# Four group-normalised residual layers, among them attention and deformable sampling

A Trainium2 kernel in raw Bass, and a series of changes to it. Each change is traced through the code, then its result is given.

The kernel keeps `x` in SBUF and runs four residual layers over it, each engine following its own program and meeting the others only through semaphores. In `layer2`, the attention layer, the tensor engine's `largest` writes a first pass of scores into ring banks 0 to 2, the vector engine reduces each head's maxima into `mx`, and `turn_maxima` transposes them into a ring bank. The scalar engine's `take_maxima` negates them, the gpsimd engine splits them into two bfloat16 parts, and DMAs put these into rows of `q_st`, so that the second pass, `scores`, in ring banks 3 to 5, has the maxima subtracted. `exponents`, `context`, `normalize` and `project` then form the softmax average and its projection. The tensor, vector and scalar engines walk the same `ROWS`, with `largest` running `LAG` steps ahead of `scores`, and `bank_free` holds back a write to a first-pass bank until its previous content has been read.

## The inputs

The reference program's inputs, by name, type and shape:

~~~text
x: float32 [16, 64, 16, 16]
L0_conv_pre_w: float32 [64, 64]
L0_conv_pre_b: float32 [64]
L0_conv_pre_gn_g: float32 [64]
L0_conv_pre_gn_b: float32 [64]
L0_conv_sp_w1: float32 [64, 16]
L0_conv_sp_b1: float32 [16]
L0_conv_sp_w2: float32 [16, 16]
L0_conv_sp_b2: float32 [16]
L0_conv_alpha_w: float32 [16, 24]
L0_conv_alpha_b: float32 [24]
L0_conv_mu_w: float32 [16, 24]
L0_conv_mu_b: float32 [24]
L0_conv_sigma_w: float32 [16, 24]
L0_conv_sigma_b: float32 [24]
L0_conv_mix_w: float32 [16, 24]
L0_conv_mix_b: float32 [24]
L0_conv_gate_w: float32 [16, 4]
L0_conv_gate_b: float32 [4]
L0_conv_post_w: float32 [64, 64]
L0_conv_post_b: float32 [64]
L0_conv_post_gn_g: float32 [64]
L0_conv_post_gn_b: float32 [64]
L1_conv_W_in: float32 [296, 64]
L1_conv_conv_w: float32 [160, 1, 3, 3]
L1_conv_conv_b: float32 [160]
L1_conv_dt_bias: float32 [8]
L1_conv_A_log: float32 [8]
L1_conv_D: float32 [8]
L1_conv_ln_g: float32 [128]
L1_conv_ln_b: float32 [128]
L1_conv_W_out: float32 [64, 128]
L2_conv_Wq: float32 [64, 64]
L2_conv_bq: float32 [64]
L2_conv_Wk: float32 [64, 64]
L2_conv_bk: float32 [64]
L2_conv_Wv: float32 [64, 64]
L2_conv_bv: float32 [64]
L2_conv_Wo: float32 [64, 64]
L2_conv_bo: float32 [64]
L3_conv_weight: float32 [64, 64, 3, 3]
L3_conv_bias: float32 [64]
L3_conv_off_w: float32 [18, 64, 3, 3]
L3_conv_off_b: float32 [18]
L3_conv_mask_w: float32 [9, 64, 3, 3]
L3_conv_mask_b: float32 [9]
~~~

## The kernel

This version passes the check below. Parts that the changes do not touch are left out, as marked.

~~~python
from contextlib import ExitStack
import numpy as np
import concourse.bass as bass
from concourse import mybir
F32 = mybir.dt.float32
BF16 = mybir.dt.bfloat16
ALU = mybir.AluOpType
ACT = mybir.ActivationFunctionType
AX = mybir.AxisListType
B, C, H, W = 16, 64, 16, 16
N = H * W
P = 128
NP = B // 2
EPS = 1e-5
G0, NB, S0 = 4, 6, 16
NPAR = 4 * NB + 1
DI, NH1, HD1, DS1 = 128, 8, 16, 16
HP, WP = H + 2, W + 2
W3 = 3
NH2, HD2 = 8, 8
NQ = B // 4
WEIGHED = (2, 3, 4, 5, 6, 7)
ONES_PAIR = 1.0019378662109375
def ds(start, size):
    return bass.ds(start, size)
def from_turn(n, first):
    return not isinstance(n, int) or n >= first
class Memory:
    semaphores = None
    def __init__(self, nc, name):
        self.nc, self.name, self.ctx = nc, name, ExitStack()
    def __enter__(self):
        self.ctx.__enter__()
        return self
    def __exit__(self, *a):
        return self.ctx.__exit__(*a)
    def sb(self, name, shape, dt=F32):
        return self.ctx.enter_context(self.nc.sbuf_tensor(f"{self.name}_{name}", shape, dt))
    def ps(self, name, shape, dt=F32):
        return self.ctx.enter_context(self.nc.psum_tensor(f"{self.name}_{name}", shape, dt))
    def sem(self, name):
        return Memory.semaphores.enter_context(self.nc.semaphore(f"{self.name}_{name}"))
    def sems(self, names):
        return [self.sem(n) for n in names.split()]
class Steps:
    def __init__(self, eng, sem, n=0):
        self.eng, self.sem, self.n = eng, sem, n
    def __call__(self, ins):
        ins.then_inc(self.sem, 1)
        self.n += 1
        self.eng.wait_ge(self.sem, self.n)
    def free(self, ins):
        ins.then_inc(self.sem, 1)
        self.n += 1
    def settle(self):
        self.eng.wait_ge(self.sem, self.n)
class NormSignals:
    def __init__(self, mem):
        self.own, self.stats_ready, self.mean_ready, self.sp_ready, self.spread_ready, self.var_ready, self.sd_ready = (
            mem.sems("norm_own norm_stats norm_mean norm_sp norm_spread norm_var norm_sd"))
        self.norms = self.own_steps = 0
        self.x_bn, self.x_stats = mem.sb("x_bn", [P, NP, 6]), mem.sem("x_stats")
# ... lines 63 to 105 left out
    def tensor(self, pe):
        on, turn = self.signals, self.turn
        pe.wait_ge(on.stats_ready, turn)
        pe.matmul(self.mean, self.avg[:], self.mv[:, :, 0], start=True, stop=True).then_inc(on.mean_ready, 1)
        pe.wait_ge(on.sp_ready, turn)
        pe.matmul(self.spread, self.avg[:], self.var[:], start=True, stop=True).then_inc(on.spread_ready, 1)
    def scalar(self, act):
        on, turn = self.signals, self.turn
        act.wait_ge(on.var_ready, turn)
        act.activation(self.sd[:], self.sp[:], ACT.Sqrt).then_inc(on.sd_ready, 1)
# ... lines 116 to 130 left out
    def load(self, sp, layers):
        for layer in layers:
            for dst, src in self.loads[layer]:
                sp.dma_start(dst, src).then_inc(self.loaded[layer], 16)
    def wait(self, eng, layer):
        eng.wait_ge(self.loaded[layer], 16 * len(self.loads[layer]))
    def named(self, names):
        return [self.tile[n] for n in names.split()]
def layer0(nc, ins, signals, weights, x, avg2, stacks):
    with Memory(nc, "L0") as m:
# ... lines 141 to 162 left out
        with nc.Block() as block:
# ... lines 164 to 179 left out
            def _(sp):
                sp.dma_start(avg2[:], ins["avg2"]).then_inc(avg_in, 16)
                for h in range(2):
                    half = slice(4 * h, 4 * h + 4)
                    sp.dma_start(x[:, half], ins["x"].rearrange("(n e) c h w -> (e c) n (h w)", e=2)[:, half]).then_inc(x_in[h], 16)
                weights.load(sp, range(4))
            @block.vector
            def _(dve):
# ... lines 188 to 195 left out
                def y1_pair(p):
                    if p % 2 == 0:
                        dve.wait_ge(y1_ready, p // 2 + 1)
                    return y1[:, p, :]
# ... lines 200 to 234 left out
                with dve.Fori(0, NP // 2) as i:
                    for q in range(2):
# ... lines 237 to 241 left out
                        dve.wait_ge(poly_ready, NB * k + NB)
                        dve.wait_ge(e_ready, k + 1)
                        dve.wait_ge(t_used, k + 1)
                        dve.tensor_tensor(t[:, q], poly[:, q], ex[:, q], ALU.mult).then_inc(t_ready, 1)
                def y2_pair(p):
                    dve.wait_ge(t_used, (p | 1) + 3)
                    return y2[:, p, :]
# ... lines 249 to 285 left out
            def _(act):
# ... lines 287 to 292 left out
                act.wait_ge(s1_ready, 1)
                act.activation(h1[:], s1, ACT.Gelu_apprx_tanh, scale=1.0 / N, bias=b_s1[0:32, :]).then_inc(h1_ready, 1)
                act.wait_ge(s2_ready, 1)
                act.activation(h2[:], s2, ACT.Gelu_apprx_tanh, bias=b_s2[:]).then_inc(h2_ready, 1)
                act.wait_ge(exp_in, 1)
                act.activation(ealpha[:], alpha[:], ACT.Exp).then_inc(exp_out, 1)
                act.activation(esigma[:], sigma[:], ACT.Exp).then_inc(exp_out, 1)
                act.activation(mix[:], par[:, :, 3 * NB:4 * NB], ACT.Exp, scale=-1.0).then_inc(exp_out, 1)
                act.activation(gate[:], par[:, :, NPAR - 1], ACT.Exp, scale=-1.0).then_inc(exp_out, 1)
                act.wait_ge(exp_out, 4)
                act.activation(lnsigma[:], esigma[:], ACT.Ln, bias=1.0).then_inc(exp_out, 1)
                with act.Fori(0, NP // 4) as i:
                    for turn in range(4):
# ... lines 306 to 310 left out
                        act.wait_ge(uu_ready, NB * (k + 1))
                        act.activation(ex[:, q], uu[:, q], ACT.Exp, scale=-1.0).then_inc(e_ready, 1)
                gn_2.scalar(act)
                act.wait_ge(norm2_ready, 1)
# ... lines 315 to 317 left out
def pad_stack(pool, edge_ready, xpad, stack):
    pool.memset(xpad[:], 0.0).then_inc(edge_ready, 1)
    pool.wait_ge(edge_ready, 1)
    pool.memset(stack[C:P, :, H * WP + WP:HP * WP], 0.0).then_inc(edge_ready, 1)
# ... lines 322 to 328 left out
def image(stack, b, n=1):
    return stack[:, ds(b, n), :].rearrange("p n (r c) -> p n r c", c=WP)
def tap(stack, b, g, n=1):
    r, c = (0, g) if g < 3 else (2, g - 3)
    return image(stack, b, n)[:, :, r:r + H, c:c + W]
class Stacks:
    def __init__(self, m):
        self.k_st, self.q_st = m.sb("k_st", [P, NQ, 4, 2, 2, N], BF16), m.sb("q_st", [P, NQ, 4, 2, 2, N], BF16)
        self.filled = m.sem("filled")
    def fill_q(self, pool, g):
        pool.memset(self.q_st[:, g].rearrange("p a b c n -> p (a b c n)").bitcast(F32), 0.0).then_inc(self.filled, 1)
    def fill_k(self, pool, g):
        pool.memset(self.k_st[:, g].rearrange("p a b c n -> p (a b c n)").bitcast(F32), ONES_PAIR).then_inc(self.filled, 1)
def layer1(nc, ins, signals, weights, x, avg2):
    with Memory(nc, "L1") as m:
# ... lines 344 to 364 left out
        with nc.Block() as block:
            @block.sync
            def _(sp):
                sp.wait_ge(edge_ready, 2)
                send_stack(sp, 0, xpad_ready, stack_in, xpad, stack)
            @block.gpsimd
            def _(pool):
                pad_stack(pool, edge_ready, xpad, stack)
                pool.wait_ge(edge_ready, 2)
                pool.memset(b_t[:], 0.0).then_inc(edge_ready, 1)
            @block.vector
            def _(dve):
# ... lines 377 to 404 left out
                def over_deviation(q):
                    dve.wait_ge(sd_ready, q + 1)
                    dve.reciprocal(sd[:], sd[:]).then_inc(scaled, 1)
                    dve.wait_ge(scaled, 2 * q + 1)
                    dve.tensor_tensor(sd[:], o[:], sd[:], ALU.mult).then_inc(scaled, 1)
                    dve.wait_ge(scaled, 2 * q + 2)
                def add(q):
                    x_quad = x[:, ds(2 * q, 2), :]
                    dve.scalar_tensor_tensor(out=x_quad, in0=sd[:], scalar=b_out[:], in1=x_quad, op0=ALU.add, op1=ALU.add).then_inc(added, 1)
                    dve.wait_ge(added, q + 1)
                    for h in range(2):
                        dve.bn_stats(signals.x_bn[:, ds(2 * q + h, 1), :].rearrange("p i s -> p (i s)"),
                                     x[:, ds(2 * q + h, 1), :].rearrange("p i s -> p (i s)")).then_inc(signals.x_stats, 1)
                def quad(q, first=False, last=False):
                    dve.tensor_copy(b_t[:, :, :, DS1:2 * DS1].rearrange("p h j k -> p (h j) k"),
                                    bt_all[:, ds(q, 1)].rearrange("p q h j k -> p (q h j) k")).then_inc(bt_copied, 1)
# ... lines 421 to 441 left out
                    dve.tensor_copy(o[:], k_ps[:]).then_inc(o_copied, 1)
                    if not first and not last:
                        add(q - 1)
                    dve.wait_ge(var_ready, q + 1)
                    dve.tensor_scalar(var[:], t_y[:, 0:2, :], EPS, None, ALU.add).then_inc(o_copied, 1)
                    if last:
                        add(q - 1)
                quad(0, first=True)
                with dve.Fori(1, NQ - 1) as q:
                    quad(q)
# ... lines 452 to 455 left out
            def _(act):
# ... lines 457 to 459 left out
                weights.wait(act, 1)
                act.activation(a_exp[:], vec[:, 6:7], ACT.Exp).then_inc(act_own, 1)
                act.wait_ge(dt_v, 1)
                act.activation(dt_e[:], dt_e[:], ACT.Exp).then_inc(dt_exp, 1)
                act.wait_ge(dt_exp, 1)
                act.wait_ge(act_own, 1)
# ... lines 466 to 468 left out
                def deviation(q):
                    act.wait_ge(o_copied, 2 * q + 4)
                    act.activation(sd[:], var[:], ACT.Sqrt).then_inc(sd_ready, 1)
                def quad(q, first):
                    act.wait_ge(conv_ready, 2 * q + 1)
                    act.wait_ge(y_ready, 2 * q + 2)
                    act.activation(xs[:], xs_ps[:], ACT.Silu, bias=vec[:, 0:1]).then_inc(acts_ready, 1)
                    act.wait_ge(conv_ready, 2 * q + 2)
                    act.activation(zs[:], z_ps[:], ACT.Silu).then_inc(acts_ready, 1)
                    if not first:
                        deviation(q - 1)
                    act.wait_ge(cen_y, q + 1)
# ... lines 481 to 487 left out
            def _(pe):
# ... lines 489 to 514 left out
                def proj_z(q):
                    for h in range(2):
                        rows = slice(C * h, C * h + C)
                        mm = pe.matmul(z_ps[:, 2 * h:2 * h + 2, :], w_z[rows], image(stack[rows], 4 * q + 2 * h, 2)[:, :, 1 - h:1 - h + H, 1:1 + W],
                                       start=True, stop=True)
                    mm.then_inc(conv_ready, 1)
                def quad(q, more):
                    pe.wait_ge(o_copied, 2 * q + 2)
                    pe.wait_ge(acts_ready, 2 * q + 1)
                    for h in range(2):
                        for j in range(4):
                            mm = pe.transpose(t_ps[:, h, j, :], xs[:, j, h * P:(h + 1) * P], ident[:])
                    mm.then_inc(xt_ready, 1)
                    if more:
# ... lines 529 to 570 left out
                for g in range(NQ):
                    for h in range(2):
                        mm = pe.transpose(t_ps[:, g // 2, 2 * (g % 2) + h, :], da[:, g, h * P:(h + 1) * P], ident[:])
                mm.then_inc(da_tps, 1)
                pe.wait_ge(cen_ready, 2)
                pe.wait_ge(bc_ready, 1)
                for g in range(NQ):
                    for h in range(2):
                        mm = pe.transpose(z_ps[:, g, h * P:(h + 1) * P], bc[:, g, h * P:(h + 1) * P], ident[:])
                mm.then_inc(bt_ready, 1)
                pe.wait_ge(y_ready, 2)
                proj_z(0)
                for q in range(NQ - 1):
                    quad(q, True)
                quad(NQ - 1, False)
def layer2(nc, ins, signals, weights, x, avg2, stacks):
    SLOTS = 8
    TOP = 6
    LOADS = 6 + 6
    LAG = 19
    place = lambda step: step + max(step - 2, 0) // 8
    turned_place = lambda n: 9 * n + 10
    place_of_turned = {turned_place(n): n for n in range(B)}
    step_at = {place(step): step for step in range(8 * B)}
    ROWS = range(-LAG, 8 * (B + 2))
    image_of = lambda c: 0 <= c < B
    with Memory(nc, "L2") as m:
        w_q, w_k, w_v, ident, w_o, b_v, vec = weights.named("w_q w_k w_v ident w_o b_v l2_vec")
        xn = m.sb("xn", [P, NP, N])
        parts = m.sb("parts", [P, 4, 2, 3, 2 * N], BF16)
        k_st, q_st = stacks.k_st, stacks.q_st
        v_all, v_x = m.sb("v_all", [P, NP, 2, 2, C]), m.sb("v_x", [P, 2, 2, NH2, 32])
        e = m.sb("e", [P, 8, 2 * N])
        full, rest = (e[:, 4 * k:4 * k + 4].rearrange("p (g s) n -> p g s n", s=2) for k in range(2))
        mx, m_neg, m_parts = m.sb("mx", [P, 2, 2, 8]), m.sb("m_neg", [8, 2, N]), m.sb("m_parts", [8, 2, 2, N], BF16)
        ctx, ctx_r, ctx_n, ctx_c = m.sb("ctx", [P, 2, 2, N]), m.sb("ctx_r", [P, 16]), m.sb("ctx_n", [P, 2, 2, 4 * HD2]), m.sb("ctx_c", [P, P])
        ring, ctx_ps, a_ps = m.ps("ring", [P, 6, 2 * N]), m.ps("ctx_ps", [P, 2 * N]), m.ps("a_ps", [P, 2 * N])
        k_bank = lambda g: [ring[:, 4], ring[:, 5], ctx_ps[:], a_ps[:]][g]
        gn = GroupNorm(m, signals, "gn", avg2, a_ps[:, 0:NP], ctx_ps[:, 0:NP], of_x=3)
        scratch = [nc.dram_tensor(f"L2_{n}_parts", (NQ, 3, 2, HD2, 4, 2, 2 * N), BF16, kind="Internal").ap() for n in "qk"]
        (own, xn_ready, q_ps_ready, k_ps_ready, full_ready, hi_ready, mid_ready, parts_ready, v_ps_ready, v_all_ready,
         pool_own) = m.sems("own xn_ready q_ps_ready k_ps_ready full_ready hi_ready mid_ready parts_ready v_ps_ready v_all_ready pool_own")
        stored = m.sems(" ".join(f"stored_{s}{g}" for g in range(NQ) for s in "qk"))
        stacked = m.sems("stacked0 stacked1 stacked2 stacked3")
        (max_ps, max_read, mx_turned, m_read, m_hi, m_ready, m_stacked, s_ready, e_ready, ev_done, ctx_ready, ctx_turned, ctx_normed, ctx_back,
         ctx_copied, o_ready, o_added, v_x_ready, norm_own, passed) = m.sems(
            "max_ps max_read mx_turned m_read m_hi m_ready m_stacked s_ready e_ready ev_done ctx_ready ctx_turned ctx_normed ctx_back "
            "ctx_copied o_ready o_added v_x_ready norm_own passed")
        def store_parts(eng, g):
            for s in range(2):
                eng.wait_ge(parts_ready, 2 * g + s + 1)
                for b in range(2):
                    dst = scratch[s][g].rearrange("t e d p b n -> b (e d p) t n")[b]
                    eng.dma_start(dst, parts[C * b:C * b + C, g, s]).then_inc(stored[2 * g + s], 16)
        def load_stacks(eng, g, s, slots=(0, 6)):
            eng.wait_ge(stacks.filled, 2 * g + 2)
            eng.wait_ge(stored[2 * g + s], 32)
            for slot, part in list(enumerate(((0, 0, 0, 1, 1, 2), (0, 1, 2, 0, 1, 0))[s]))[slots[0]:slots[1]]:
                src = scratch[s][g, part].rearrange("e d p b n -> (e d) (p b n)")
                dst = (q_st, k_st)[s][slot:P:SLOTS, g]
                eng.dma_start(dst.rearrange("r p b n s -> r (p b n s)"), src).then_inc(stacked[g], 16)
        with nc.Block() as block:
            @block.sync
            def _(sp):
                sp.sem_inc(m_stacked, 128)
                def send_maxima(i, j):
# ... lines 637 to 639 left out
                    for h in range(2):
                        for t in range(2):
                            row = C * h + SLOTS * t + TOP
                            dst = q_st[row:row + 1, ds(i, 1), :, b, j // 2, :].rearrange("t i p s -> t (i p) s")
                            sp.dma_start(dst, m_parts[4 * h:4 * h + 4, b, t, :]).then_inc(m_stacked, 16)
                    sp.wait_ge(m_stacked, 64 * n + 192)
# ... lines 646 to 654 left out
            def _(pool):
                pool.memset(v_x[:], 0.0).then_inc(pool_own, 1)
                pool.wait_ge(pool_own, 1)
                pool.memset(v_x[:, :, :, :, HD2:HD2 + 1], 1.0).then_inc(pool_own, 1)
                for g in range(NQ):
                    for s in range(2):
# ... lines 661 to 666 left out
                for n in range(B):
                    i, b = divmod(n, 2)
                    pool.wait_ge(m_read, n + 1)
                    pool.wait_ge(m_stacked, 64 * n + 64)
                    pool.tensor_copy(m_parts[:, b, 0], m_neg[:, b]).then_inc(m_hi, 1)
                    pool.wait_ge(m_hi, n + 1)
                    pool.tensor_tensor(m_parts[:, b, 1], m_neg[:, b], m_parts[:, b, 0], ALU.subtract).then_inc(m_ready, 1)
                    if n > 1:
                        pool.wait_ge(ev_done, 2 * n - 2)
                    pool.tensor_copy(v_x[:, b, :, :, 0:HD2],
                                     v_all[:, i, :, b, :].rearrange("p t (h d) -> p t h d", d=HD2)).then_inc(v_x_ready, 1)
                    if n < 6:
                        g, third = 2 + n // 3, n % 3
# ... lines 680 to 682 left out
            def _(dve):
                gn.vector(dve)
                for p in range(NP):
                    dve.tensor_scalar(xn[:, p, :], x[:, p, :], gn.scale[:, p:p + 1], gn.shift[:, p:p + 1],
                                      ALU.mult, ALU.add).then_inc(xn_ready, 1)
                step = Steps(dve, own)
                for g in range(NQ):
                    for s in range(2):
                        dve.wait_ge(hi_ready, 2 * g + s + 1)
                        if g > 1:
                            dve.wait_ge(parts_ready, 2 * g + s - 3)
                        step(dve.tensor_tensor(rest[:, g % 2, s], full[:, g % 2, s], parts[:, g, s, 0], ALU.subtract))
                        dve.tensor_copy(parts[:, g, s, 1], rest[:, g % 2, s]).then_inc(mid_ready, 1)
                for h in range(2):
                    dve.wait_ge(v_ps_ready, h + 1)
                    dve.tensor_tensor(v_all[:, 4 * h:4 * h + 4].rearrange("p n t e c -> p (n t) (e c)"),
                                      ring[:, 2 * h:2 * h + 2].rearrange("p a (t c) -> p (a t) c", c=P),
                                      b_v[:, :].unsqueeze(1).broadcast_to([P, 8, P]), ALU.add).then_inc(v_all_ready, 1)
                def largest(step):
                    n, k = divmod(step, 8)
                    if k == 0 and n > 1:
                        dve.wait_ge(mx_turned, n - 1)
                    dve.wait_ge(max_ps, step + 1)
                    head = 4 * (k % 2) + k // 2
                    dve.tensor_reduce(mx[:, n % 2, :, head], ring[:, place(step) % 3].rearrange("p (q s) -> p q s", q=2), AX.X, ALU.max).then_inc(max_read, 1)
                def normalize(n):
                    dve.wait_ge(ctx_turned, n + 1)
                    if n:
                        dve.wait_ge(ctx_back, n)
                    cols = a_ps[:, :].rearrange("p (g q j k) -> p (g q) j k", g=2, q=2, j=4)
                    dve.reciprocal(ctx_r[:].rearrange("p (a j) -> p a j", j=4), cols[:, :, :, HD2]).then_inc(norm_own, 1)
                    dve.wait_ge(norm_own, n + 1)
                    for q in range(2):
                        dve.tensor_tensor(ctx_n[:, q].rearrange("p g (j d) -> p g j d", d=HD2), cols[:, q::2, :, 0:HD2],
                                                 ctx_r[:].rearrange("p (g q j) -> p g q j", g=2, q=2)[:, :, q, :].unsqueeze(3).broadcast_to([P, 2, 4, HD2]),
                                                 ALU.mult).then_inc(ctx_normed, 1)
                def add(n):
                    i, b = divmod(n, 2)
                    half = slice(C * b, C * b + C)
                    dve.wait_ge(o_ready, n + 1)
                    dve.scalar_tensor_tensor(out=x[half, i, :], in0=a_ps[half, N:2 * N], scalar=vec[half, 2:3], in1=x[half, i, :],
                                             op0=ALU.add, op1=ALU.add).then_inc(o_added, 1)
                    if b == 1:
                        dve.wait_ge(o_added, n + 1)
                        dve.bn_stats(signals.x_bn[:, i, :], x[:, i, :]).then_inc(signals.x_stats, 1)
                for v in ROWS:
                    c, k = divmod(v, 8)
                    if v + LAG < 8 * B:
                        largest(v + LAG)
                    if k == 3 and image_of(c - 2):
                        add(c - 2)
                    if k == 5 and image_of(c - 1):
                        normalize(c - 1)
            @block.scalar
            def _(act):
                gn.scalar(act)
                weights.wait(act, 2)
                for g in range(NQ):
                    for s, src, ready in ((0, ring[:, g], q_ps_ready), (1, k_bank(g), k_ps_ready)):
                        act.wait_ge(ready, g + 1)
                        if g > 1:
                            act.wait_ge(mid_ready, 2 * g + s - 3)
                        act.activation(full[:, g % 2, s], src, ACT.Identity, bias=vec[:, s:s + 1]).then_inc(full_ready, 1)
                        act.wait_ge(full_ready, 2 * g + s + 1)
                        act.activation(parts[:, g, s, 0], src, ACT.Identity, bias=vec[:, s:s + 1]).then_inc(hi_ready, 1)
                for g in range(2):
                    load_stacks(act, g, 1)
                act.wait_ge(parts_ready, 2 * NQ)
                def exponents(v):
                    c, k = divmod(v, 8)
                    act.wait_ge(s_ready, v + 1)
                    if k % 4 == 0 and c:
                        act.wait_ge(ev_done, 2 * c - 1 + k // 4)
                    act.activation(e[:, k], ring[:, 3 + v % 3], ACT.Exp, scale=HD2 ** -0.5).then_inc(e_ready, 1)
                def take_maxima(n):
                    act.wait_ge(mx_turned, n + 1)
                    if n > 1:
                        act.wait_ge(m_ready, n - 1)
                    act.activation(m_neg[:, n % 2], ring[0:8, turned_place(n) % 3, 0:N], ACT.Copy, scale=-1.0).then_inc(m_read, 1)
                def take_turned(c):
                    act.wait_ge(ctx_back, c + 1)
                    if c:
                        act.wait_ge(o_ready, c)
                    act.activation(ctx_c[:], a_ps[:, 0:P], ACT.Copy).then_inc(ctx_copied, 1)
                def take_context(c):
                    act.wait_ge(ev_done, 2 * c + 2)
                    if c > 1:
                        act.wait_ge(ctx_turned, c - 1)
                    act.activation(ctx[:, c % 2].rearrange("p g n -> p (g n)"), ctx_ps[:], ACT.Copy).then_inc(ctx_ready, 1)
                for v in ROWS:
                    c, k = divmod(v, 8)
                    if 0 <= v < 8 * B:
                        exponents(v)
                    if k == 6 and image_of(c + 2):
                        take_maxima(c + 2)
                    if k == 1 and image_of(c - 2):
                        take_turned(c - 2)
                    if k == 2 and image_of(c - 1):
                        take_context(c - 1)
            @block.tensor
            def _(pe):
                gn.tensor(pe)
                weights.wait(pe, 2)
                for g in range(NQ):
                    pe.wait_ge(xn_ready, 2 * g + 2)
                    pe.matmul(ring[:, g], w_q[:], xn[:, 2 * g:2 * g + 2, :], start=True, stop=True).then_inc(q_ps_ready, 1)
                    pe.matmul(k_bank(g), w_k[:], xn[:, 2 * g:2 * g + 2, :], start=True, stop=True).then_inc(k_ps_ready, 1)
                for h in range(2):
                    pe.wait_ge(hi_ready, 4 * h + 4)
                    for p in range(4 * h, 4 * h + 4):
                        for t in range(2):
                            mm = pe.matmul(ring[:, p // 2, (2 * (p % 2) + t) * P:(2 * (p % 2) + t + 1) * P], xn[:, p, t * P:(t + 1) * P], w_v[:],
                                           start=True, stop=True)
                    mm.then_inc(v_ps_ready, 1)
                pe.wait_ge(v_all_ready, 2)
                pe.wait_ge(hi_ready, 2 * NQ)
                def rows_of(st, n, h, p):
                    g, j = divmod(n, 4)
                    return st[C * h:C * h + C, g, p, j % 2, j // 2, :]
                def bank_free(place):
                    if place - 3 in step_at:
                        pe.wait_ge(max_read, step_at[place - 3] + 1)
                    if place - 3 in place_of_turned:
                        pe.wait_ge(m_read, place_of_turned[place - 3] + 1)
                def largest(step):
                    n, k = divmod(step, 8)
                    h, p = k % 2, k // 2
                    if step % 32 == 0:
                        pe.wait_ge(stacked[step // 32], LOADS * 16)
                    bank_free(place(step))
                    for q in range(2):
                        mm = pe.matmul(ring[:, place(step) % 3, q * N:(q + 1) * N], rows_of(q_st, n, h, p)[:, q * P:(q + 1) * P], rows_of(k_st, n, h, p),
                                       start=True, stop=True)
                    mm.then_inc(max_ps, 1)
                def scores(v):
                    c, k = divmod(v, 8)
                    h, p = k % 2, k // 2
                    if k == 0:
                        pe.wait_ge(m_stacked, 64 * c + 192)
                    if v > 2:
                        pe.wait_ge(e_ready, v - 2)
                    for t in range(2):
                        mm = pe.matmul(ring[:, 3 + v % 3, t * N:(t + 1) * N], rows_of(k_st, c, h, p)[:, t * P:(t + 1) * P], rows_of(q_st, c, h, p),
                                       start=True, stop=True)
                    mm.then_inc(s_ready, 1)
                def turn_maxima(n):
                    pe.wait_ge(max_read, 8 * n + 8)
                    bank_free(turned_place(n))
                    for q in range(2):
                        mm = pe.transpose(ring[0:8, turned_place(n) % 3, q * P:(q + 1) * P], mx[:, n % 2, q, :], ident[:])
                    mm.then_inc(mx_turned, 1)
                def context(c, g, t):
                    if t == 0:
                        pe.wait_ge(e_ready, 8 * c + 4 * g + 4)
                        pe.wait_ge(v_x_ready, c + 1)
                        if c:
                            pe.wait_ge(ctx_ready, c)
                    for j in range(4):
                        mm = pe.matmul(ctx_ps[32 * j:32 * j + 32, g * N:(g + 1) * N], v_x[:, c % 2, t, 4 * g + j, :],
                                       e[:, 4 * g + j, t * N:(t + 1) * N], start=(t == 0), stop=(t == 1))
                    if t == 1:
                        mm.then_inc(ev_done, 1)
                def turn_context(c):
                    pe.wait_ge(ctx_ready, c + 1)
                    if c:
                        pe.wait_ge(o_added, c)
                    for four in range(2):
                        for q in range(2):
                            mm = pe.transpose(a_ps[:, (2 * four + q) * P:(2 * four + q + 1) * P], ctx[:, c % 2, four, q * P:(q + 1) * P], ident[:])
                    mm.then_inc(ctx_turned, 1)
                def turn_back(c):
                    pe.wait_ge(ctx_normed, 2 * c + 2)
                    pe.transpose(a_ps[:, 0:P], ctx_n[:].rearrange("p q g c -> p (q g c)"), ident[:]).then_inc(ctx_back, 1)
                def project(c):
                    pe.wait_ge(ctx_copied, c + 1)
                    half = slice(C * (c % 2), C * (c % 2) + C)
                    for q in range(2):
                        mm = pe.matmul(a_ps[half, N + q * P:N + (q + 1) * P], w_o[:, q, :], ctx_c[:], start=True, stop=True)
                    mm.then_inc(o_ready, 1)
                for v in ROWS:
                    c, k = divmod(v, 8)
                    if v + LAG < 8 * B:
                        largest(v + LAG)
                    if 0 <= v < 8 * B:
                        scores(v)
                    if k == 0 and image_of(c - 2):
                        turn_back(c - 2)
                    if k == 6 and image_of(c + 2):
                        turn_maxima(c + 2)
                    if k in (1, 2) and image_of(c - 1):
                        context(c - 1, 1, k - 1)
                    if k == 3 and image_of(c - 2):
                        project(c - 2)
                    if k == 5 and image_of(c - 1):
                        turn_context(c - 1)
                    if k in (6, 7) and image_of(c):
                        context(c, 0, k - 6)
def layer3(nc, ins, signals, weights, x, avg2):
    KK = 9
    TN = KK * N
    TW = KK * C // 3
    CH = 4
    THIRD = TN // 3
    with Memory(nc, "L3") as m:
# ... lines 887 to 895 left out
        row_ps, col_ps, acc = m.ps("row_ps", [P, 2, 2, 2 * N]), m.ps("col_ps", [P, 2, 2 * N]), m.ps("acc", [P, 2, 2 * N])
        off_ps = lambda g: row_ps[:, g // 2, g % 2, 0:N]
        gn = GroupNorm(m, signals, "gn", avg2, acc[:, 0, 0:NP], acc[:, 1, 0:NP], of_x=4)
        off_dram = nc.dram_tensor("L3_offsets", (B, 3 * KK, N), F32, kind="Internal").ap()
# ... lines 900 to 909 left out
            def weigh_hat(c, j):
                cut = slice(THIRD * j, THIRD * j + THIRD)
                eng.wait_ge(hat_ready, 3 * c + j + 1)
                eng.wait_ge(mask_in[j], 16 * c + 16)
                eng.tensor_tensor(hat[0:C, cut], hat[0:C, cut], mask[:, cut], ALU.mult).then_inc(masked, 1)
            def take_rest(c, j):
                cut = slice(THIRD * j, THIRD * j + THIRD)
                if from_turn(3 * c + j, 2):
                    eng.wait_ge(parts_ready, 3 * c + j - 1)
                eng.wait_ge(hi_ready, 3 * c + j + 1)
                eng.tensor_tensor(rest[:, j % 2], hat[:, cut], parts[:, 0, cut], ALU.subtract).then_inc(rest_ready, 1)
            def take_last(c, j):
                cut = slice(THIRD * j, THIRD * j + THIRD)
                eng.wait_ge(mid_ready, 3 * c + j + 1)
                eng.tensor_tensor(parts[:, 2, cut], rest[:, j % 2], parts[:, 1, cut], ALU.subtract).then_inc(parts_ready, 1)
            return ((weigh_hat, 0), (weigh_hat, 1), (take_rest, 0), (weigh_hat, 2), (take_rest, 1), (take_last, 0),
                    (take_rest, 2), (take_last, 1), (take_last, 2))
        with nc.Block() as block:
            @block.sync
            def _(sp):
# ... lines 930 to 932 left out
                def store_offsets(quads):
                    for j in range(4):
                        sp.dma_start(by_place[j, 0:2 * KK, quads], off[32 * j:32 * j + 2 * KK, quads]).then_inc(off_stored, 16)
                def store_masks(quads):
                    for j in range(4):
                        sp.dma_start(by_place[j, 2 * KK:, quads], sig[32 * j + 2 * KK:32 * j + 3 * KK, quads]).then_inc(mask_stored, 16)
                def load_positions(c, j):
                    taps = slice(KK * j // 3, KK * (j + 1) // 3)
                    for k in range(2):
                        src = off_dram[ds(CH * c, CH), KK * k:KK * k + KK][:, taps].rearrange("u r n -> u (r n)").unsqueeze(0).broadcast_to([H, CH, THIRD])
                        sp.dma_start(hat[C * k:C * k + C, THIRD * j:THIRD * j + THIRD], src).then_inc(hat_in[j], 16)
                def load_masks(c, j):
                    taps = slice(KK * j // 3, KK * (j + 1) // 3)
                    src = off_dram[ds(CH * c, CH), 2 * KK:][:, taps].rearrange("u r n -> u (r n)").unsqueeze(0).broadcast_to([H, CH, THIRD])
                    sp.dma_start(mask[:, THIRD * j:THIRD * j + THIRD], src).then_inc(mask_in[j], 16)
                def send_hats(b):
                    for k in range(2):
                        for e in range(2):
                            first = C * k + 2 * b + e
                            sp.dma_start(hats[C * k:C * k + 3 * H, b, e, :], parts[first:C * k + C:CH]).then_inc(hats_in[b], 16)
                def next_chunk(i, more):
                    sp.wait_ge(parts_ready, 3 * i + 6)
                    for b in range(2):
                        sp.wait_ge(s_used, KK * (2 * i + b) + 10)
                        send_hats(b)
                        if more and b == 0:
                            for j in range(3):
                                load_positions(i + 2, j)
# ... lines 961 to 987 left out
            def _(pool):
                pad_stack(pool, edge_ready, xpad, stack)
                with pool.Fori(1, B // CH) as c:
                    for hat_step, j in hat_split(pool):
                        hat_step(c, j)
            @block.vector
            def _(dve):
                gn.vector(dve)
                dve.wait_ge(edge_ready, 2)
                for p in range(NP):
                    dst = xpad[:, p, :].rearrange("p (r c) -> p r c", c=WP)[:, 1:1 + H, 1:1 + W]
                    dve.tensor_scalar(dst, x[:, p, :].rearrange("p (r c) -> p r c", c=W), gn.scale[:, p:p + 1], gn.shift[:, p:p + 1],
                                      ALU.mult, ALU.add).then_inc(xpad_ready, 1)
                weights.wait(dve, 3)
                dve.tensor_copy(sel[:], sel_f[:]).then_inc(sel_ready, 1)
                for n in range(2):
                    dve.tensor_scalar(xn[:, n, :], x[:, n, :], gn.scale[:, n:n + 1], gn.shift[:, n:n + 1], ALU.mult, ALU.add).then_inc(xn_ready, 1)
                def take_first_image(b, w, k):
                    dve.wait_ge(first_ready, w + 1)
                    dve.tensor_copy(t_sb[:, b, k // 3, ds(k % 3 * TW, TW)], acc[:, b, N:N + TW]).then_inc(first_read, 1)
# ... lines 1008 to 1013 left out
                def sample(n, t):
                    u, q = KK * n + t, (n + t) % 2
                    more = n < NP - 1
                    c = 8 + 15 * n + col_step(t - 2, more) if t > 1 else 7 + 15 * n if t or not n else 5 + 15 * n
                    if n == 0 and t == 0:
                        c = 6
                    dve.wait_ge(row_ready, u + 1)
# ... lines 1021 to 1023 left out
                def add(n):
                    dve.wait_ge(s_used, KK * n + KK + 2)
                    dve.scalar_tensor_tensor(out=x[:, n, :], in0=acc[:, n % 2, 0:N], scalar=vec[:, 2:3], in1=x[:, n, :],
                                             op0=ALU.add, op1=ALU.add).then_inc(added, 1)
# ... lines 1028 to 1038 left out
            def _(act):
# ... lines 1040 to 1047 left out
                def take_distance(c, j):
                    cut = slice(THIRD * j, THIRD * j + THIRD)
                    act.wait_ge(hat_in[j], 32 * c + 32)
                    act.activation(hat[:, cut], hat[:, cut], ACT.Abs, bias=vec[:, 1:2]).then_inc(dist_ready, 1)
                def make_hat(c, j):
                    cut = slice(THIRD * j, THIRD * j + THIRD)
                    act.wait_ge(dist_ready, 3 * c + j + 1)
                    act.activation(hat[:, cut], hat[:, cut], ACT.Relu, bias=1.0, scale=-1.0).then_inc(hat_ready, 1)
                def take_first(c, j):
                    cut = slice(THIRD * j, THIRD * j + THIRD)
                    act.wait_ge(masked, 3 * c + j + 1)
                    if from_turn(c, 1):
                        for b in range(2):
                            act.wait_ge(hats_in[b], 64 * c)
                    act.activation(parts[:, 0, cut], hat[:, cut], ACT.Copy).then_inc(hi_ready, 1)
                def take_second(c, j):
                    cut = slice(THIRD * j, THIRD * j + THIRD)
                    act.wait_ge(rest_ready, 3 * c + j + 1)
                    act.activation(parts[:, 1, cut], rest[:, j % 2], ACT.Copy).then_inc(mid_ready, 1)
                def take_cols(v, c):
                    act.wait_ge(col_ready, c + 1)
                    if v > 2:
                        act.wait_ge(s_ready, v)
                    act.activation(cols[:, v % 3], col_ps[:, c % 2], ACT.Copy).then_inc(col_read, 1)
                def take_t(b, c, k):
                    act.wait_ge(col_ready, c + 1)
                    act.activation(t_sb[:, b, k // 3, ds(KK * C + k % 3 * TW, TW)], col_ps[:, c % 2, 0:TW], ACT.Copy).then_inc(col_read, 1)
                def norm(n):
                    act.wait_ge(col_ready, 15 * n - 23)
                    act.activation(xn[:, n % 2, :], x[:, n, :], ACT.Identity, scale=gn.scale[:, n:n + 1], bias=gn.shift[:, n:n + 1]).then_inc(xn_ready, 1)
                hat_steps = ((take_distance, 0), (make_hat, 0), (take_distance, 1), (make_hat, 1), (take_first, 0), (take_distance, 2),
                             (make_hat, 2), (take_first, 1), (take_second, 0), (take_first, 2), (take_second, 1), (take_second, 2))
# ... lines 1080 to 1124 left out
                def spread_rows(v):
                    n, t = divmod(v, KK)
                    pe.wait_ge(s_ready, v + 1)
                    for h in range(2):
                        mm = pe.matmul(row_ps[:, v % 2, h], sel[0:3 * H, h], hats[0:3 * H, n % 2, :, t * N:(t + 1) * N], start=True, stop=True)
                    mm.then_inc(row_ready, 1)
# ... lines 1131 to 1173 left out
def col_step(t, more):
    return t + sum(w < t for w in WEIGHED) if more else t
# ... lines 1176 to 1193 left out
            def _(sp):
                sp.dma_start(out.rearrange("(n e) c h w -> (e c) n (h w)", e=2), x[:]).then_inc(x_out, 16)
                sp.wait_ge(x_out, 16)
def two_blocks(a):
    r, c = a.shape
    out = np.zeros((2 * r, 2 * c), a.dtype)
    out[:r, :c], out[r:, c:] = a, a
    return out
def lay_out(a):
# ... lines 1203 to 1209 left out
    t["l0_vec"] = np.stack([np.tile(a["L0_conv_" + n], 2) for n in names], 1)
    t["w_s1"] = two_blocks(a["L0_conv_sp_w1"])
    t["b_s1"] = np.tile(a["L0_conv_sp_b1"], 2)[:, None]
    t["w_s2"] = np.tile(two_blocks(a["L0_conv_sp_w2"]), (1, G0))
    t["b_s2"] = np.tile(a["L0_conv_sp_b2"], 2 * G0)[:, None]
# ... lines 1215 to 1223 left out
    t["w_z"] = np.tile(w[:, :DI], (2, 1))
    t["w_in"] = np.tile(w[:, DI:2 * DI + 2 * DS1], (2, 1))
    t["w_dt"] = np.concatenate([np.pad(w[:, 2 * DI + 2 * DS1:], ((0, 0), (0, 32 - NH1))), none[:, :32]])
    t["w_out"], t["w_out2"] = a["L1_conv_W_out"].T, np.tile(a["L1_conv_W_out"].T, (1, 2))
# ... lines 1228 to 1231 left out
    heads = lambda v: np.tile(np.pad(v, (0, 32 - NH1)), 4)
    cb = a["L1_conv_conv_b"]
    t["l1_vec"] = np.stack([cb[:DI], np.tile(cb[DI:], 4), np.repeat(a["L1_conv_D"], HD1), a["L1_conv_ln_g"], a["L1_conv_ln_b"],
# ... lines 1235 to 1239 left out
    t["b_v"] = np.tile(a["L2_conv_bv"], (P, 2))
    t["l2_vec"] = np.stack([np.tile(v, 2) for v in (a["L2_conv_bq"][order], a["L2_conv_bk"][order], a["L2_conv_bo"])], 1)
# ... lines 1242 to 1246 left out
    t["w_all"] = np.tile(a["L3_conv_weight"].transpose(1, 2, 3, 0).reshape(C, -1), (2, 1))
    bias = np.concatenate([a["L3_conv_off_b"][0::2], a["L3_conv_off_b"][1::2], a["L3_conv_mask_b"]])
    t["l3_vec"] = np.stack([np.tile(np.pad(bias, (0, 32 - 27)), 4), -(part % C // 4).astype(f), np.tile(a["L3_conv_bias"], 2)], 1)
# ... lines 1250 to 1260 left out
    t["b_par"] = np.tile(np.repeat(b, 16, 0), (2, 1))
    return t
def kernel(**inputs):
# ... lines 1264 to 1267 left out
    for name, a in lay_out({k: np.asarray(v) for k, v in inputs.items()}).items():
        a = np.ascontiguousarray(a)
        arrays[f"in_{name}"] = a
        ins[name] = nc.dram_tensor(f"in_{name}", a.shape, mybir.dt.from_np(a.dtype), kind="ExternalInput").ap()
    out = nc.dram_tensor("out_x", (B, C, H, W), F32, kind="ExternalOutput").ap()
# ... lines 1273 to 1276 left out
~~~

## The check

Each version is built for the chip and then run in the instruction-level simulator with its race detector on. The run must end, and the outputs must be finite and agree with the reference within bounds. A version can fail by a data race (a PSUM bank conflict among them), a semaphore race, a deadlock, NaN or inf, wrong values, a read of memory that it has not written, or a refusal by the build. The simulator fills memory that was never written with NaN and refuses most reads of bytes that still belong to an earlier tile.

## Change 1, to the kernel above

~~~diff
--- before.py
+++ after.py
@@ -826,10 +826,13 @@
                                        start=True, stop=True)
                     mm.then_inc(s_ready, 1)
                 def turn_maxima(n):
-                    pe.wait_ge(max_read, 8 * n + 8)
-                    bank_free(turned_place(n))
+                    pe.wait_ge(max_read, 4 * n + 4)
+                    if n in (1, 2):
+                        pe.wait_ge(m_read, n)
+                    if n > 2:
+                        pe.wait_ge(ctx_ready, n - 2)
                     for q in range(2):
-                        mm = pe.transpose(ring[0:8, turned_place(n) % 3, q * P:(q + 1) * P], mx[:, n % 2, q, :], ident[:])
+                        mm = pe.transpose(ctx_ps[0:8, q * P:(q + 1) * P], mx[:, n % 2, q, :], ident[:])
                     mm.then_inc(mx_turned, 1)
                 def context(c, g, t):
                     if t == 0:
~~~

This change has turn_maxima transpose mx into ctx_ps instead of a ring bank, and replaces its waits with max_read at 4 * n + 4, m_read for n of 1 and 2, and ctx_ready above that. Two things are to be checked: whether max_read at 4 * n + 4 implies all eight reductions of image n into mx, and whether take_maxima reads the bank that turn_maxima writes.

The vector engine's `largest` ends in `.then_inc(max_read, 1)` once per step, and an image has eight steps, so image n is complete in `mx` only at `max_read` 8 * n + 8. For n = 0 the new `pe.wait_ge(max_read, 4 * n + 4)` asks for 4. The tensor engine reaches `turn_maxima(0)` in row -10, directly after `largest(9)`, whose `bank_free` looked back at place 6 and waited for 7. So 7 is the highest count it has asked for.

The eighth reduction, step 7, writes head 4 * 1 + 3 = 7. The transpose reads all eight columns of `mx[:, 0, q, :]`, so it reads column 7 unordered with that write. This is a race on `mx`.

`take_maxima` still reads `ring[0:8, turned_place(n) % 3, 0:N]`, which is bank 1, while the transposes now go to `ctx_ps`. It therefore negates raw scores of step 7, a second fault. It is met later, because `take_maxima(0)` first waits for `mx_turned`, which only the racing transposes raise.

Verdict: it fails with a data race.

Result: the version failed with a data race.

~~~text
RaceCondition: Single-core race (core 0)
READ(L2_mx) without proper synchronization with prior op WRITE(L2_mx) which is DVE instruction #315, but this READ is only synchronized with DVE instructions through #314.
Prior Instruction I-2047 : DVE TensorReduce wait:S[L2_max_ps]>=8 out=[dt.float32@L2_mx_set+7:[[32, 128], [8, 2]]] in=[dt.float32@L2_ring_set+512:[[3072, 128], [256, 2], [1, 256]]] op=AluOpType.max axis=AxisListType.X  update:S[L2_max_read]++1
Current Instruction I-2996 :  PE Matmult wait:S[L2_max_read]>=4 out=[dt.float32@L2_ctx_ps_set:[[512, 8], [1, 128]]] in=[dt.float32@all_ident_set:[[128, 128], [1, 128]], dt.float32@L2_mx_set:[[32, 128], [1, 8]]] start_tensor_calc=True stop_tensor_calc=True is_transpose=True tile_size=(128, 32) tile_position=(0, 0) 
~~~

## Change 2, to the kernel above

~~~diff
--- before.py
+++ after.py
@@ -700,11 +700,12 @@
                                       b_v[:, :].unsqueeze(1).broadcast_to([P, 8, P]), ALU.add).then_inc(v_all_ready, 1)
                 def largest(step):
                     n, k = divmod(step, 8)
-                    if k == 0 and n > 1:
+                    if k == 1 and n > 1:
                         dve.wait_ge(mx_turned, n - 1)
-                    dve.wait_ge(max_ps, step + 1)
-                    head = 4 * (k % 2) + k // 2
-                    dve.tensor_reduce(mx[:, n % 2, :, head], ring[:, place(step) % 3].rearrange("p (q s) -> p q s", q=2), AX.X, ALU.max).then_inc(max_read, 1)
+                    dve.wait_ge(max_ps, step // 2 + 1)
+                    first = (step - 1) % 4
+                    dve.tensor_reduce(mx[:, n % 2, :, k // 2::4].rearrange("p q h -> p h q"),
+                                      ring[:, first:first + 2].rearrange("p h (q s) -> p h q s", q=2), AX.X, ALU.max).then_inc(max_read, 1)
                 def normalize(n):
                     dve.wait_ge(ctx_turned, n + 1)
                     if n:
~~~

This change makes the vector engine's largest reduce two adjacent ring banks per call into two heads of mx, waiting for max_ps at step // 2 + 1. Two things are to be checked: whether banks first and first + 1 are those that the tensor engine's largest filled for those two heads, and whether max_ps at step // 2 + 1 implies that both banks' matmuls have finished.

The tensor engine's `largest` is untouched: step s goes to `ring[:, place(step) % 3]`, so it uses banks 0, 1 and 2 only. The vector engine now takes `first = (step - 1) % 4` and is still called for every step. Step 0 gives banks 3 and 4, which hold older projections. Step 1 gives banks 0 and 1, where steps 0 and 1 do go. Step 3 gives banks 2 and 3, while the tensor engine put step 3 in bank 0. The bank maps differ.

`max_ps` rises once per step on the tensor engine, yet step 1 waits for `step // 2 + 1` = 1, which says only that step 0 has finished. `bank_free(1)` looks at place -2, which is in neither table, so the matmuls of step 1 into bank 1 follow without a wait. The reduction of step 1 reads bank 1 unordered with them, and the Trainium skill's PSUM page says the hardware does not arbitrate such a meeting.

The call for step 0 reads wrong data but meets no writer: banks 3 and 4 were finished with before `largest(0)`. The race comes at step 1.

Verdict: it fails with a data race.

Result: the version failed with a data race.

~~~text
PsumBankConflict: PSUM bank conflict (core 0): DVE READ(L2_ring) and the earlier PE WRITE(L2_ring) both use PSUM bank 1, partitions 0-31, and nothing orders them: the earlier instruction is PE instruction #431 and engine DVE is only synchronized with PE instructions through #429. Two engines may not access one 2048-byte PSUM bank within the same 32-partition quadrant at the same time, reads included and whether or not their bytes overlap (here partitions 0-127 on PE and 0-127 on DVE): the bank is one single-ported RAM per partition and the hardware does not arbitrate. On trn2 the NEFF runs to completion and NRT reports TRAINIUM_NC_ERROR_TYPE_PSUM_COLLISION (NRT_EXEC_COMPLETED_WITH_ERR, code 1004), a colliding read can return corrupted data and a colliding Activation or DVE write is mostly dropped; measured for every pairing of a PE write, an Activation read or write and a DVE read or write in one block, clean across quadrants and across banks. Order the two with a semaphore wait, or put them on different banks. (neuron-cc's scheduler fences such pairs, in a pass concourse does not run; Tile serializes the accesses to each PSUM bank.)
[cut]
~~~

## Change 3, to the kernel above

~~~diff
--- before.py
+++ after.py
@@ -835,6 +835,8 @@
                     if t == 0:
                         pe.wait_ge(e_ready, 8 * c + 4 * g + 4)
                         pe.wait_ge(v_x_ready, c + 1)
+                        if g == 0 and c + 2 < B:
+                            pe.wait_ge(m_read, c + 3)
                         if c:
                             pe.wait_ge(ctx_ready, c)
                     for j in range(4):
@@ -867,7 +869,7 @@
                         scores(v)
                     if k == 0 and image_of(c - 2):
                         turn_back(c - 2)
-                    if k == 6 and image_of(c + 2):
+                    if k == 4 and image_of(c + 2):
                         turn_maxima(c + 2)
                     if k in (1, 2) and image_of(c - 1):
                         context(c - 1, 1, k - 1)
~~~

This change issues turn_maxima two rows earlier, at k == 4, and makes context for g == 0 wait for m_read at c + 3. Two things are to be checked: whether the ring bank of turned_place(n) is free at the earlier row, and whether the scalar engine can reach take_maxima(c + 2) without anything the tensor engine issues after that wait.

In row 8c + 4 the tensor engine issues `largest(8c + 23)`, the last step of image n = c + 2, at place 9n + 7, then `turn_maxima(n)` at place 9n + 10. Both are ring bank 1. `pe.wait_ge(max_read, 8 * n + 8)` and `bank_free` ask for the same count, so the bank has been reduced and `mx` is complete. The vector engine can reach that last reduction: `add(c - 2)` before it takes `o_ready` c - 1 from row 8c + 3. The next four steps, at places 9n + 8, 9n + 9, 9n + 11 and 9n + 12, use banks 2, 0, 2 and 0. Bank 1 returns at place 9n + 13, where `bank_free` waits for `m_read` n + 1. The bank is free and stays intact.

`context(c, 0, 0)` stands in row 8c + 6, after that row's `scores`. The scalar engine's `take_maxima(c + 2)` follows `exponents(8c + 6)`, which needs `s_ready` 8c + 7 from those scores. It needs `mx_turned` c + 3 from row 8c + 4 and `m_ready` c + 1, image c's split, whose parts the DMAs had already sent when `scores(8c)` passed its wait for `m_stacked` 64c + 192. Its earlier waits, `ev_done` 2c and `ctx_back` c - 1, are met by rows 8c + 2 and 8c. All of this precedes the new wait, and `c + 2 < B` caps its target at 16.

Verdict: it passes the check.

Result: the version passed the check.

## Change 4, on top of change 3

~~~diff
--- before.py
+++ after.py
@@ -773,7 +773,7 @@
                     c, k = divmod(v, 8)
                     if 0 <= v < 8 * B:
                         exponents(v)
-                    if k == 6 and image_of(c + 2):
+                    if k == 4 and image_of(c + 2):
                         take_maxima(c + 2)
                     if k == 1 and image_of(c - 2):
                         take_turned(c - 2)
@@ -835,8 +835,6 @@
                     if t == 0:
                         pe.wait_ge(e_ready, 8 * c + 4 * g + 4)
                         pe.wait_ge(v_x_ready, c + 1)
-                        if g == 0 and c + 2 < B:
-                            pe.wait_ge(m_read, c + 3)
                         if c:
                             pe.wait_ge(ctx_ready, c)
                     for j in range(4):
@@ -869,7 +867,7 @@
                         scores(v)
                     if k == 0 and image_of(c - 2):
                         turn_back(c - 2)
-                    if k == 4 and image_of(c + 2):
+                    if k == 6 and image_of(c + 2):
                         turn_maxima(c + 2)
                     if k in (1, 2) and image_of(c - 1):
                         context(c - 1, 1, k - 1)
~~~

This change moves take_maxima to k == 4 on the scalar engine, returns turn_maxima to k == 6 on the tensor engine, and drops the m_read wait from context. Two things are to be checked: whether the tensor engine can reach turn_maxima(c + 2) while the scalar engine waits for mx_turned in row 4, and whether context writes no bank whose turned maxima are still unread.

The scalar engine stops in row 8c + 4, after `exponents(8c + 4)`, until `turn_maxima(c + 2)` in row 8c + 6 raises `mx_turned` to c + 3. Its other wait, `m_ready` c + 1, is image c's split, whose parts the DMAs had already sent when `scores(8c)` passed its wait for `m_stacked` 64c + 192. Before that, `scores(8c + 5)` and `scores(8c + 6)` ask for `e_ready` 8c + 3 and 8c + 4, which exponents through 8c + 3 supply. With n = c + 2, the `largest` calls at places 9n + 8 and 9n + 9 look back at places 9n + 5 and 9n + 6, both vector-engine reductions. `turn_context(c - 1)` needs `ctx_ready` c, raised by `take_context(c - 1)` in scalar row 8c + 2, and `o_added` c - 1 from the vector engine. `turn_maxima` itself asks for `max_read` 8n + 8 and stands before `context` in row 6. Each of these waits is met by scalar work before the stop or by the vector engine, so no circle closes.

The turned maxima lie in ring bank (9n + 10) % 3 = 1. `context` writes `ctx_ps`, a tensor of its own beside the six ring banks. Bank 1 is next written at place 9n + 13, where `bank_free` waits for `m_read` n + 1, so no unread maxima are overwritten.

Verdict: it passes the check.

Result: the version passed the check.

## Change 5, on top of change 3

~~~diff
--- before.py
+++ after.py
@@ -700,11 +700,12 @@
                                       b_v[:, :].unsqueeze(1).broadcast_to([P, 8, P]), ALU.add).then_inc(v_all_ready, 1)
                 def largest(step):
                     n, k = divmod(step, 8)
-                    if k == 0 and n > 1:
+                    if k == 1 and n > 1:
                         dve.wait_ge(mx_turned, n - 1)
-                    dve.wait_ge(max_ps, step + 1)
-                    head = 4 * (k % 2) + k // 2
-                    dve.tensor_reduce(mx[:, n % 2, :, head], ring[:, place(step) % 3].rearrange("p (q s) -> p q s", q=2), AX.X, ALU.max).then_inc(max_read, 1)
+                    dve.wait_ge(max_ps, step // 2 + 1)
+                    first = (step - 1) % 4
+                    dve.tensor_reduce(mx[:, n % 2, :, k // 2::4].rearrange("p q h -> p h q"),
+                                      ring[:, first:first + 2].rearrange("p h (q s) -> p h q s", q=2), AX.X, ALU.max).then_inc(max_read, 1)
                 def normalize(n):
                     dve.wait_ge(ctx_turned, n + 1)
                     if n:
@@ -758,7 +759,7 @@
                     act.wait_ge(mx_turned, n + 1)
                     if n > 1:
                         act.wait_ge(m_ready, n - 1)
-                    act.activation(m_neg[:, n % 2], ring[0:8, turned_place(n) % 3, 0:N], ACT.Copy, scale=-1.0).then_inc(m_read, 1)
+                    act.activation(m_neg[:, n % 2], ctx_ps[0:8, 0:N], ACT.Copy, scale=-1.0).then_inc(m_read, 1)
                 def take_turned(c):
                     act.wait_ge(ctx_back, c + 1)
                     if c:
@@ -773,7 +774,7 @@
                     c, k = divmod(v, 8)
                     if 0 <= v < 8 * B:
                         exponents(v)
-                    if k == 6 and image_of(c + 2):
+                    if k == 4 and image_of(c + 2):
                         take_maxima(c + 2)
                     if k == 1 and image_of(c - 2):
                         take_turned(c - 2)
@@ -799,21 +800,18 @@
                 def rows_of(st, n, h, p):
                     g, j = divmod(n, 4)
                     return st[C * h:C * h + C, g, p, j % 2, j // 2, :]
-                def bank_free(place):
-                    if place - 3 in step_at:
-                        pe.wait_ge(max_read, step_at[place - 3] + 1)
-                    if place - 3 in place_of_turned:
-                        pe.wait_ge(m_read, place_of_turned[place - 3] + 1)
                 def largest(step):
                     n, k = divmod(step, 8)
                     h, p = k % 2, k // 2
                     if step % 32 == 0:
                         pe.wait_ge(stacked[step // 32], LOADS * 16)
-                    bank_free(place(step))
+                    if step > 3:
+                        pe.wait_ge(max_read, (step - 4) // 2 + 1)
                     for q in range(2):
-                        mm = pe.matmul(ring[:, place(step) % 3, q * N:(q + 1) * N], rows_of(q_st, n, h, p)[:, q * P:(q + 1) * P], rows_of(k_st, n, h, p),
+                        mm = pe.matmul(ring[:, step % 4, q * N:(q + 1) * N], rows_of(q_st, n, h, p)[:, q * P:(q + 1) * P], rows_of(k_st, n, h, p),
                                        start=True, stop=True)
-                    mm.then_inc(max_ps, 1)
+                    if step % 2:
+                        mm.then_inc(max_ps, 1)
                 def scores(v):
                     c, k = divmod(v, 8)
                     h, p = k % 2, k // 2
@@ -826,10 +824,13 @@
                                        start=True, stop=True)
                     mm.then_inc(s_ready, 1)
                 def turn_maxima(n):
-                    pe.wait_ge(max_read, 8 * n + 8)
-                    bank_free(turned_place(n))
+                    pe.wait_ge(max_read, 4 * n + 4)
+                    if n in (1, 2):
+                        pe.wait_ge(m_read, n)
+                    if n > 2:
+                        pe.wait_ge(ctx_ready, n - 2)
                     for q in range(2):
-                        mm = pe.transpose(ring[0:8, turned_place(n) % 3, q * P:(q + 1) * P], mx[:, n % 2, q, :], ident[:])
+                        mm = pe.transpose(ctx_ps[0:8, q * P:(q + 1) * P], mx[:, n % 2, q, :], ident[:])
                     mm.then_inc(mx_turned, 1)
                 def context(c, g, t):
                     if t == 0:
~~~

This change has largest cycle through ring banks 0 to 3 with one max_ps per pair and a two-bank reduction, and turns the maxima through ctx_ps. Two things are to be checked: whether ring bank 3 is never shared by largest and by scores at 3 + v % 3, and whether the vector engine's largest calls raise max_read once per pair, as the tensor engine's waits count it.

`largest` now writes `ring[:, step % 4, ...]`, and `scores` still writes `ring[:, 3 + v % 3, ...]`. In row 0 the tensor engine issues `largest(19)` into bank 3 and then `scores(0)`, also into bank 3, with a wait for `m_stacked` and none for `max_read`. Bank 3 is shared, and step 19 can be overwritten before it is reduced. That is a fault, but row 0 lies 19 rows after the first row.

The vector engine's loop still reads `if v + LAG < 8 * B:` and so calls `largest` for every step, even ones included. In row -19 step 0 waits for `max_ps` 1, which the tensor engine raises after step 1, and takes `first = (0 - 1) % 4` = 3, so it reads banks 3 and 4. The tensor engine's `if step > 3` lets steps 2 and 3 follow without a wait, and step 3 writes bank 3. This read and that write have no order between them, so they race on bank 3 at the first reduction.

`max_read` also rises twice per pair: step 4 asks for 1, which the call for step 0 supplies without having read bank 0.

Verdict: it fails with a data race.

Result: the version failed with a data race.

~~~text
PsumBankConflict: PSUM bank conflict (core 0): DVE READ(L2_ring) and the earlier PE WRITE(L2_ring) both use PSUM bank 3, partitions 0-31, and nothing orders them: the earlier instruction is PE instruction #435 and engine DVE is only synchronized with PE instructions through #431. Two engines may not access one 2048-byte PSUM bank within the same 32-partition quadrant at the same time, reads included and whether or not their bytes overlap (here partitions 0-127 on PE and 0-127 on DVE): the bank is one single-ported RAM per partition and the hardware does not arbitrate. On trn2 the NEFF runs to completion and NRT reports TRAINIUM_NC_ERROR_TYPE_PSUM_COLLISION (NRT_EXEC_COMPLETED_WITH_ERR, code 1004), a colliding read can return corrupted data and a colliding Activation or DVE write is mostly dropped; measured for every pairing of a PE write, an Activation read or write and a DVE read or write in one block, clean across quadrants and across banks. Order the two with a semaphore wait, or put them on different banks. (neuron-cc's scheduler fences such pairs, in a pass concourse does not run; Tile serializes the accesses to each PSUM bank.)
[cut]
~~~
